# A change to a kernel

A Trainium2 kernel in raw Bass. Each change is traced through the code before it is run; then its result is given, and at the end why.

## The inputs

From the reference program:

~~~python
kernel_name = 'mk_hybrid_d1_jaxref_r4_43a904'
~~~

The reference program's inputs, by name, type and shape:

~~~text
L0_attn_a_x: float32 [2, 1024, 512]
L0_attn_a_W_qkv: float32 [1536, 512]
L0_attn_a_b_qkv: float32 [1536]
L0_attn_a_W_out: float32 [512, 512]
L0_attn_a_b_out: float32 [512]
L0_attn_b_w_qkv: float32 [512, 1536]
L0_attn_b_b_qkv: float32 [1536]
L0_attn_b_w_proj: float32 [512, 512]
L0_attn_b_b_proj: float32 [512]
L0_ffn_w_gate: float32 [2048, 512]
L0_ffn_w_up: float32 [2048, 512]
L0_ffn_w_down: float32 [512, 2048]
~~~

## The kernel

This version passes the check below. Parts that the changes do not touch are left out, as marked.

~~~python
from contextlib import ExitStack
import concourse.bass as bass
from concourse import mybir
F32 = mybir.dt.float32
F32R = mybir.dt.float32r
BF16 = mybir.dt.bfloat16
ALU = mybir.AluOpType
ACT = mybir.ActivationFunctionType
P = 128
BATCH, TOKENS, DIM, HIDDEN, HEADS = 2, 1024, 512, 2048, 16
LAYERS = 2
HEAD = DIM // HEADS
# ... lines 13 to 24 left out
BLOCKS = HIDDEN // BLOCK
STEPS = BLOCKS * CHUNKS
LAST = BATCH * LAYERS - 1
STAGE_BEFORE = 18
QUAD_FIRST, QUAD_LAST = 2, BLOCKS - 2
QUADS = QUAD_LAST - QUAD_FIRST + 1
QUAD_STEPS = range(2 * QUAD_FIRST, 2 * QUAD_LAST + 2)
PRODUCTS = ("m1", "m7", "m6", "m5", "m3", "m4", "m2")
OUTPUTS = ((1, 1), (0, 1), (1, 0), (0, 0))
KEPT = ("m1", "m6", "m5")
ADDED = ((1, 1), (1, 0), (0, 0))
ROWS_BEHIND = ("m7", "m6", "m6", "m5")
ROW_STEPS = (*range(2 * QUAD_FIRST), *(2 * b + 1 - c for b in range(QUAD_FIRST, QUAD_LAST) for c in range(2)),
             *range(2 * QUAD_LAST, STEPS))
SLOT = 1024
V_SLOTS, QK_SLOT0, WO_SLOT0, FFN_SLOT0 = (0, 1), 2, 2 + GROUPS, 4 + GROUPS
SLOTS = FFN_SLOT0 + 3 * BLOCKS
SPLIT_BEFORE = {1: QK_SLOT0 + 2, 2: QK_SLOT0 + 3, 3: WO_SLOT0, 4: WO_SLOT0 + 1, 5: FFN_SLOT0, 7: FFN_SLOT0 + 1}
LOAD_BESIDE = {1: WO_SLOT0, 2: WO_SLOT0 + 1, 3: FFN_SLOT0, 4: FFN_SLOT0 + 1, 6: FFN_SLOT0 + 2}
PLACES = 5
LENT_PLACES = (0, 1)
ATTN_PLACES = (2, 4, 3, 3, 2, 4, 3, 2)
FFN_PLACES = (4, 1, 0, 3, 2)
AHEAD = QK_SLOT0 + 1
DIFF_STEPS = (2, 3)
DIFFS_AT = FFN_SLOT0 + 5
def place(i):
    return ATTN_PLACES[i] if i < FFN_SLOT0 else FFN_PLACES[(i - FFN_SLOT0) % PLACES]
def slot_before(i):
    return max((j for j in range(i) if place(j) == place(i)), default=None)
def unit(u):
    return u // CHUNKS, u % CHUNKS
def narrow(u, j):
    return j >= key_tiles(u) - 2
def key_tiles(u):
    return CT * (unit(u)[1] + 1)
def downs_after(s):
    return {0: (0,), 1: ()}.get(s, (s - 1,))
EARLY = {1: 2, 3: 12, 5: 9, 7: 12}
def score_tiles(u):
    tiles = [("s1", u + 1, s) for s in range(GH * CT)][EARLY.get(u + 1, 0):]
    ahead = [("s1", u + 2, s) for s in range(EARLY.get(u + 2, 0))]
    return tiles + ahead[:1] + [("mt", u + 1)] + ahead[1:]
SIDE_UNITS = (2, *range(3, UNITS, 2))
RING_VALUES = 2
SIDE_ORDER = ([("v", t) for t in range(RING_VALUES, TT)] + [(w, u) for u in SIDE_UNITS for w in "qk"]
# ... lines 71 to 77 stand in the diff
        if 0 <= u < UNITS - 2 and u + 2 not in SIDE_UNITS:
            yield from (("q", u + 2), ("k", u + 2))
        yield from score_tiles(u)
    yield from (*(("op", t) for t in range(CT)), ("ln2", 0), ("ln2", 1))
def ring_order():
    yield from (("ln1", 0), ("ln1", 1))
    yield from attention_ring()
    yield from (("gu", 0, 0), ("gu", 0, 1), ("ln2", 2), ("ln2", 3))
# ... lines 86 to 92 stand in the diff
def ring_parts():
    for name in attention_ring():
        if name[0] in "qk":
            yield from ((name, part) for part in PROJECT_PARTS)
        elif name[0] not in ("op", "ln2"):
            yield name, None
    yield from ((("op", t), part) for t, part in OUT_STEPS)
    yield from ((("ln2", r), None) for r in range(2))
OUT_STEPS = ((0, OUT_PARTS[0]), (1, OUT_PARTS[0]), (0, OUT_PARTS[1]), (1, OUT_PARTS[1]), (2, (0, 4)), (3, (0, 4)))
ACT_PARTS = (("q", 0), ("k", 0), ("ln1", 2), ("ln1", 3), *((w, u) for u in range(1, UNITS) for w in "qk"),
             ("ln2", 0), ("ln2", 1))
def side_parts():
    for name in SIDE_ORDER:
        if name[0] == "v":
            yield from ((name, (k, k + 1)) for k in range(KT))
        elif name[0] != "op":
            yield from ((name, part) for part in PROJECT_PARTS)
def weighed(u, j):
# ... lines 111 to 147 stand in the diff
RING_USES = len(RING)
assert RING_USES % 2 == 0 and SLOTS % 2 == 0
J_BASE = [sum(key_tiles(v) for v in range(u)) for u in range(UNITS)]
KEY_STEPS = sum(key_tiles(u) for u in range(UNITS))
S2_STEPS = GH * KEY_STEPS
ROWS = STEPS * CT
HID_TILES = STEPS * BT
# ... lines 155 to 161 stand in the diff
    return SUMMED.index(u) * GH * CT + s
SUM_TILES = len(SUMMED) * GH * CT
def block_kernel(nc, x_in, attn_w, ffn_w, qk_bias, row_bias, out):
    with ExitStack() as ctx:
        def sb(name, shape, dt=F32):
            return ctx.enter_context(nc.sbuf_tensor(name, shape, dt))
        def sem(name):
            return ctx.enter_context(nc.semaphore(name))
        x = sb("x", [P, TT, DIM])
        xt_hi = sb("xt_hi", [P, KT, TOKENS], F32R)
        xt_lo = sb("xt_lo", [P, KT, TOKENS], F32R)
        v_at = nc.sbuf_base
        v = sb("v", [P, TT, DIM])
        diff_hi = nc.alloc_sbuf_tensor_at("diff_hi", [P, 4, 2, CHUNK], F32R, offset=v_at)
        attn_at = nc.sbuf_base
        attn = sb("attn", [P, GROUPS, TOKENS])
        diff_lo = nc.alloc_sbuf_tensor_at("diff_lo", [P, 4, 2, CHUNK], F32R, offset=attn_at)
        area_at = nc.sbuf_base
        area = sb("area", [P, K_BUFS + Q_BUFS + PLACES - len(LENT_PLACES), 2 * SLOT], F32R)
        area_f32 = nc.alloc_sbuf_tensor_at("area_f32", [P, K_BUFS, 2 * SLOT], F32, offset=area_at)
        kq_stack = area[:, 0:K_BUFS + Q_BUFS, :].rearrange("p b (h n) -> p b h n", h=GH)
        k_stack = kq_stack[:, 0:K_BUFS, :, :]
        q_stack = kq_stack[:, K_BUFS:, :, :]
        h_parts = q_stack[:, 0:2, :, :].rearrange("p b (s t) n -> p b s t n", s=2)
        prob = sb("prob", [P, PROB_BUFS, GH, CHUNK])
        silu = prob[:, 0, 0:2, :]
        kq_at = nc.sbuf_base
        kq_parts = sb("kq_parts", [P, 4, CHUNK], F32R)
        xt_late = nc.alloc_sbuf_tensor_at("xt_late", [P, KT, CHUNK], F32, offset=kq_at)
        mask_row = sb("mask_row", [P, TOKENS], BF16)
        xn = sb("xn", [P, 2, DIM])
        sum_out = xn[:, :, :].bitcast(BF16)
        w_stage = sb("w_stage", [P, 2, SLOT])
        masked = sb("masked", [P, MASKED_BUFS, TOKENS])
        row_sum = sb("row_sum", [P, GH * CT])
        row_log = sb("row_log", [P, GH * CT])
        row_inv = sb("row_inv", [P, GH * CT])
        table_out = sb("table_out", [1, 1])
        recip = sb("recip", [P, CHUNK])
        diff_f32 = attn[:, :, :].rearrange("p i (k n) -> p i k n", k=2)
        kept = {"m1": prob[:, 0, 2:4, :], "m6": prob[:, 1, 2:4, :], "m5": xn}
        bias_rows = sb("bias_rows", [P, 2, DIM])
        bias_qk = sb("bias_qk", [P, 2, GROUPS])
        ident = sb("ident", [P, P])
        ones = sb("ones", [P, HEAD])
        row_max = sb("row_max", [P, 2, GH * CT])
# ... lines 208 to 265 left out
        def staged_tile(t):
            return masked[:, t // 2, t % 2 * DIM:(t % 2 + 1) * DIM] if t < 2 * MASKED_BUFS else prob[:, PROB_BUFS - 1, t - 2 * MASKED_BUFS, :]
# ... lines 268 to 338 left out
        def _(sp):
# ... lines 340 to 342 left out
                j = i % SLOTS
                src = attn_src[j] if j < FFN_SLOT0 else ffn_w[j - FFN_SLOT0]
                sp.dma_start(w_stage[:, j % 2, :], src).then_inc(w_loaded[j % 2], 16)
            def load_biases(layer):
                sp.dma_start(bias_qk[:, :, :], qk_bias[layer]).then_inc(bias_loaded, 16)
                for r in range(2):
                    sp.dma_start(bias_rows[:, r, :], row_bias[layer, r:r + 1, :].to_broadcast([P, DIM])
                                 ).then_inc(bias_loaded, 16)
            def stack_qk(it, u, h):
                if h == 0:
                    if u in SIDE_UNITS:
                        sp.wait_ge(side_taken, side_done(it, ("k", u)))
                    else:
                        sp.wait_ge(ring_drained, drained(it, ("k", u)))
                    if u >= Q_BUFS:
                        sp.wait_ge(s2_full, it * S2_STEPS + GH * J_BASE[u - Q_BUFS + 1])
                kb, qb = k_buffer(u), K_BUFS + q_buffer(u)
                rows = slice(h * HEAD, (h + 1) * HEAD)
                for n, (k, q) in enumerate(STACKED):
                    src = parts_of(u)[rows, k:q + 1:q - k, :].bitcast(F32)
                    dst = kq_stack[n * HEAD:(n + 1) * HEAD, kb:qb + 1:qb - kb, h, :].bitcast(F32)
                    sp.dma_start(dst, src).then_inc(kq_stacked[u % 2][h], 16)
            def stack_max(it, u):
                sp.wait_ge(ring_drained, drained(it, ("mt", u)))
                for r, part in ((3 * HEAD, nm_hi), (3 * HEAD + 1, nm_lo)):
                    row = q_stack[r:r + 1, q_buffer(u), :, :].rearrange("p h (t n) -> p (h t) n", n=P)
                    sp.dma_start(row.bitcast(F32), part[:, :].bitcast(F32)).then_inc(max_stacked[u % 2], 16)
            def load_x(batch, c):
                for t in range(c * CT, (c + 1) * CT):
                    sp.dma_start(x[:, t, :], x_in[batch, t * P:(t + 1) * P, :]).then_inc(x_loaded[c], 16)
            def stage_x(it, batch):
                sp.wait_ge(row_summed, it * SUM_TILES + SUM_TILES + MASKED_BUFS)
                sp.wait_ge(pv_done, it * KEY_STEPS + KEY_STEPS)
                for t in range(TT):
                    sp.dma_start(staged_tile(t), x_in[batch, t * P:(t + 1) * P, :]).then_inc(x_staged[t // CT], 16)
            load_x(0, 0)
            for i in range(2):
                load_weights(i, None, attn_w[0])
            load_x(0, 1)
            load_biases(0)
            for i in range(2, AHEAD):
                load_weights(i, None, attn_w[0])
            for b in range(BATCH):
                for layer in range(0, LAYERS):
                    it = b * LAYERS + layer
                    own, other = attn_w[layer], attn_w[1 - layer]
                    stacks = iter([(u, h) for u in range(UNITS) for h in range(GH)])
                    maxima = iter(range(UNITS))
                    loads = iter(range(AHEAD, FFN_SLOT0 + 4))
                    for what in "".join(SP_ORDER):
                        if what == "k":
                            u, h = next(stacks)
                            stack_qk(it, u, h)
                        elif what == "m":
                            stack_max(it, next(maxima))
                        else:
                            load_weights(next(loads), it, own)
                    if it < LAST:
                        sp.wait_ge(out_bias_added, it * TT + TT)
                        load_biases(1 - layer)
                    for i in range(FFN_SLOT0 + 4, SLOTS + (AHEAD if it < LAST else 0)):
                        if i == STAGE_BEFORE and it < LAST and first_layer(it + 1):
                            stage_x(it, b + 1)
                        load_weights(i, it, own if i < SLOTS else other)
                for c in range(CHUNKS):
                    for n in range(CT + AFTER_STORE):
                        if n < CT:
                            t = c * CT + n
                            sp.wait_ge(rows_drained, rows_taken(b * LAYERS + LAYERS, t - TT))
                            sp.dma_start(out[b, t * P:(t + 1) * P, :], x[:, t, :]).then_inc(x_stored[t], 16)
                        if n >= AFTER_STORE and b < BATCH - 1:
                            t = c * CT + n - AFTER_STORE
                            sp.wait_ge(x_stored[t], b * 16 + 16)
                            sp.dma_start(x[:, t, :], x_in[b + 1, t * P:(t + 1) * P, :]).then_inc(x_loaded[c], 16)
            for s in x_loaded:
                sp.wait_ge(s, 16 * CT * BATCH)
            for s in x_staged:
                sp.wait_ge(s, 16 * CT * (BATCH - 1))
            for s in x_stored:
                sp.wait_ge(s, 16 * BATCH)
            for s in w_loaded:
                sp.wait_ge(s, 16 * (BATCH * LAYERS * SLOTS // 2))
            sp.wait_ge(bias_loaded, 48 * BATCH * LAYERS)
        @block.gpsimd
        def _(pool):
            def split_weights(it, i):
                j = i % SLOTS
                n = it * SLOTS + i
                pool.wait_ge(w_loaded[j % 2], (it * (SLOTS // 2) + i // 2 + 1) * 16)
                b, part = divmod(j - FFN_SLOT0, 3)
                if part < 2 and QUAD_FIRST <= b <= QUAD_LAST:
                    quad_sums(it, b, part, w_stage[:, j % 2, :])
                    s_split(it, b, part)
                before = slot_before(j)
                if i >= SLOTS:
                    before = max(q for q in range(SLOTS) if place(q) == place(j))
                if before is not None:
                    after = last_product(before)
                    if after[0] == "product":
# ... lines 442 to 512 left out
            def mask_probs(it, u, d):
                step = J_BASE[u] + key_tiles(u) - CT + d
                pool.wait_ge(prob_ready, it * S2_STEPS + GH * (step + 1))
                tile = prob[:, step % PROB_BUFS, :, d * P:(d + 1) * P]
                pool.affine_select(out=tile, in_=tile, compare_op=ALU.is_ge, fill=0.0, base=0,
                                   pattern=[[0, GH], [1, P]], channel_multiplier=-1).then_inc(mask_done, 1)
            def add_out_bias(it, t):
                if t == 0:
                    pool.wait_ge(bias_loaded, it * 48 + 48)
                if t % CT == 0:
                    if first_layer(it):
                        pool.wait_ge(x_loaded[t // CT], (it // LAYERS + 1) * (16 * CT))
                    pool.wait_ge(xn_ready, it * 2 * TT + t + CT)
                pool.tensor_tensor(x[:, t, :], x[:, t, :], bias_rows[:, 1, :], ALU.add).then_inc(out_bias_added, 1)
            def split_attn(it, u):
                g, c = unit(u)
                cols = slice(c * CHUNK, (c + 1) * CHUNK)
                pool.wait_ge(side_full, side_done(it, ("k", UNITS - 1)))
                pool.wait_ge(attn_ready, it * UNITS + u + 1)
                pool.tensor_scalar(xt_hi[:, g, cols], attn[:, g, cols], 1.0, 0.0, ALU.mult, ALU.add
                                   ).then_inc(attn_hi_done, 1)
                pool.wait_ge(attn_hi_done, it * (UNITS - 1) + u + 1)
                pool.tensor_tensor(xt_lo[:, g, cols], attn[:, g, cols], xt_hi[:, g, cols].bitcast(F32), ALU.subtract
                                   ).then_inc(attn_split, 1)
            pool.memset(ident[:, :], 0.0).then_inc(const_ready, 1)
            pool.memset(mask_row[:, :], 0.0).then_inc(const_ready, 1)
            pool.memset(minus_half[:, :], -0.5).then_inc(const_ready, 1)
            pool.wait_ge(const_ready, 3)
            pool.affine_select(out=ident[:, :], in_=ident[:, :], compare_op=ALU.not_equal, fill=1.0, base=0,
                               pattern=[[-1, P]], channel_multiplier=1).then_inc(const_ready, 1)
            tri = mask_row[:, TOKENS - P:TOKENS]
            pool.affine_select(out=tri, in_=tri, compare_op=ALU.is_ge, fill=-3e38, base=0,
                               pattern=[[-1, P]], channel_multiplier=1).then_inc(const_ready, 1)
            pool.wait_ge(const_ready, CONSTS)
            pool.memset(k_stack[3 * HEAD:3 * HEAD + 2, 1:, :, :].bitcast(F32), 1.0).then_inc(ones_ready, 1)
            pool.wait_ge(ones_ready, 1)
            inverse_deviation(0, 0, 0)
            pool.wait_ge(xn_ready, CT)
            for i in V_SLOTS:
                hi, lo = w_part(i, slice(0, SLOT))
                pool.wait_ge(w_hi_done, i + 1)
                pool.tensor_tensor(lo, w_stage[:, i, :], hi.bitcast(F32), ALU.subtract).then_inc(w_split, 1)
            for i in range(len(V_SLOTS), AHEAD):
                split_weights(0, i)
            def iteration(it):
                pool.wait_ge(w_split, it * SLOTS + AHEAD)
                pool.wait_ge(rows_drained, rows_taken(it - 1, ROWS - 1))
                pool.memset(k_stack[3 * HEAD:3 * HEAD + 2, 0, :, :].bitcast(F32), 1.0).then_inc(ones_ready, 1)
                pool.wait_ge(ones_ready, 2 * it + 2)
                splits = iter((AHEAD, *range(QK_SLOT0 + 2, FFN_SLOT0 + 3)))
                masks = iter([(u, d) for u in range(UNITS) for d in range(CT)])
                biased = iter(range(TT))
                attended = iter(range(UNITS - 1))
                deviations = iter(((0, 1), (1, 0), (1, 1)))
                for what in "".join(POOL_ORDER):
                    if what == "w":
                        split_weights(it, next(splits))
                    elif what == "m":
                        mask_probs(it, *next(masks))
                    elif what == "b":
                        add_out_bias(it, next(biased))
                    elif what == "a":
                        split_attn(it, next(attended))
                    else:
                        inverse_deviation(it, *next(deviations))
                pool.wait_ge(xn_ready, it * 2 * TT + 2 * TT)
                for i in range(FFN_SLOT0 + 3, SLOTS + (2 if it < LAST else 0)):
                    if i == DIFFS_AT:
                        pool.wait_ge(ring_drained, drained(it, ("ln2", 3)))
                        for n in range(6):
                            diff_sum(it, n)
                    split_weights(it, i)
                if it == LAST:
                    return
                pool.wait_ge(product_full, products(it, QUAD_LAST, "m3", 1))
                pool.wait_ge(w_split, it * SLOTS + SLOTS + 2)
                pool.memset(k_stack[3 * HEAD:3 * HEAD + 2, 1:, :, :].bitcast(F32), 1.0).then_inc(ones_ready, 1)
                pool.wait_ge(ones_ready, 2 * it + 3)
                inverse_deviation(it + 1, 0, 0)
                for i in range(SLOTS + 2, SLOTS + AHEAD):
                    split_weights(it, i)
            for it in range(BATCH * LAYERS):
                iteration(it)
        @block.scalar
        def _(act):
            def xt_to_hi(it, name):
                r = name[1]
                act.wait_ge(ring_full, full(it, name))
                src = buffer_of(name)[:, :, :].rearrange("p t (k n) -> p k t n", n=P)
                dst = xt_hi[:, :, 2 * r * P:(2 * r + 2) * P].rearrange("p k (t n) -> p k t n", n=P)
                if name in (("ln2", 2), ("ln2", 3)):
                    late = xt_late[:, :, 2 * (r - 2) * P:2 * (r - 1) * P].rearrange("p k (t n) -> p k t n", n=P)
                    act.activation(late, src, ACT.Copy)
                act.activation(dst, src, ACT.Copy).then_inc(xt_hi_ready, 1)
            def iteration(it):
                def qk_to_hi(u, w):
                    g, _ = unit(u)
                    wait_projected(act.wait_ge, it, u, w)
                    if u >= 2 and w == 0:
                        before = u - 1 if u > 2 else 0
                        for h in range(GH):
                            act.wait_ge(kq_stacked[before % 2][h], stacked(it, before, len(STACKED)))
                    elif u == 0 and w == 0:
                        act.wait_ge(bias_loaded, it * 48 + 48)
                    act.activation(parts_of(u)[:, 2 - 2 * w, :], projected(u, w), ACT.Identity,
                                   bias=bias_qk[:, w, g:g + 1]).then_inc(qk_hi_ready, 1)
                def exps(u, j, heads):
                    step = J_BASE[u] + j
                    off = max(0, j - CT * unit(u)[1]) * P
                    if heads[0] == 0 and step >= PROB_BUFS:
                        act.wait_ge(pv_done, it * KEY_STEPS + step - PROB_BUFS + 1)
                    if narrow(u, j):
                        for h in heads[::2]:
                            act.wait_ge(s2_full, it * S2_STEPS + GH * step + h + 2)
                            src = scores_at(u, j, h, 2).rearrange("p (h n) -> p h n", h=2)
                            act.activation(prob[:, step % PROB_BUFS, h:h + 2, off:], src, ACT.Exp,
                                           scale=SCALE).then_inc(prob_ready, 2)
                        return
                    for h in heads:
                        act.wait_ge(s2_full, it * S2_STEPS + GH * step + h + 1)
                        act.activation(prob[:, step % PROB_BUFS, h, off:], scores_at(u, j, h), ACT.Exp,
# ... lines 634 to 646 left out
                def row_sums(u, t):
                    act.wait_ge(ring_drained, drained(it, ("s1", u, t)))
                    k = tile_index(u, t)
                    tile = masked[:, k % MASKED_BUFS, 0:(CT + t % CT + 1) * P]
                    act.activation(tile, tile, ACT.Exp, bias=row_max[:, u % 2, t:t + 1], scale=-1.0,
                                   accum_out=row_sum[:, t:t + 1]).then_inc(row_summed, 1)
                def row_logs(u):
                    act.wait_ge(row_summed, it * SUM_TILES + tile_index(u, GH * CT - 1) + 1 + MASKED_BUFS)
                    act.activation(row_log[:, :], row_sum[:, :], ACT.Ln).then_inc(log_done, 1)
                    act.wait_ge(log_done, shifts(it, u))
                    act.activation(row_inv[:, :], row_log[:, :], ACT.Exp, scale=-1.0).then_inc(inverse_done, 1)
                def silus(s, t):
                    n = s * BT + t
                    act.wait_ge(ring_full, full(it, ("gu", s, t)))
                    if n >= 2:
                        before = s - 1 if s - 1 not in QUAD_STEPS else QUAD_STEPS[0] - 1
                        act.wait_ge(ring_drained, drained(it, ("gu", before, t)))
                    act.activation(silu[:, n % 2, :], buffer_of(("gu", s, t))[:, 0, :], ACT.Silu
                                   ).then_inc(silu_ready, 1)
                def diff_to_hi(i):
                    act.wait_ge(diff_step, it * 6 + (1, 3, 4, 6)[i])
                    act.activation(diff_hi[:, i, :, :], diff_f32[:, i, :, :], ACT.Copy
                                   ).then_inc(diff_hi_done, 1)
                def keep(b, m, w):
                    if b > QUAD_FIRST:
                        act.wait_ge(h_ready, low_count(it, b - 1, ADDED[("m5", "m6", "m1").index(m)]))
                    act.wait_ge(product_full, products(it, b, m, w))
                    act.activation(kept[m][:, w, :], quad_bank("x", w), ACT.Copy).then_inc(product_kept, 1)
                def quad_silu(b, which):
                    if which in ADDED:
                        act.wait_ge(sum_taken, added(it, b, which, 0))
                        src = dst = kept_of(which)[:, 0, :]
                    else:
                        act.wait_ge(product_full, products(it, b, "m3", 0))
                        if b > QUAD_FIRST:
                            act.wait_ge(h_ready, low_count(it, b - 1, which))
                        src, dst = quad_bank("x", 0), recip[:, :]
                    act.activation(dst, src, ACT.Silu).then_inc(silu_ready, 1)
                def hidden_hi(s, t):
                    if s >= 2:
                        act.wait_ge(rows_full, it * ROWS + row_at(s - 2, CT - 1) + 1)
                    act.wait_ge(hidden_done, it * HID_TILES + s * BT + t + 1)
                    act.activation(h_parts[:, s % 2, 0, t, :], buffer_of(("gu", s, t))[:, 1, :], ACT.Copy
                                   ).then_inc(h_hi_done, 1)
                def quad_hi(b, which):
                    t, c = which
                    act.wait_ge(rows_full, it * ROWS + row_at(2 * b - 2 + c, CT - 1) + 1)
                    act.wait_ge(hidden_done, h_count(it, b, which))
                    act.activation(h_parts[:, c, 0, t, :], up_of(which), ACT.Copy).then_inc(h_hi_done, 1)
                weights = iter([(u, j, heads) for u in range(UNITS) for j in range(key_tiles(u))
                                for heads in (((0, 1), (2, 3)) if narrow(u, j) else ((0,), (1,), (2,), (3,)))])
                rows = iter([(u, t) for u in SUMMED for t in range(GH * CT)])
                parts = iter(ACT_PARTS)
                units = iter(range(UNITS))
                for what in "".join(ACT_ORDER):
                    if what == "e":
                        exps(*next(weights))
                    elif what == "r":
                        u_sum, t = next(rows)
                        row_sums(u_sum, t)
                        if t == GH * CT - 1:
                            row_logs(u_sum)
                    elif what == "o":
                        evacuate(next(units))
                    else:
                        name = next(parts)
                        if name[0] in "qk":
                            qk_to_hi(name[1], "qk".index(name[0]))
                        else:
                            xt_to_hi(it, name)
                load_table(ACT.Silu)
                for t in range(BT):
                    silus(0, t)
                    hidden_hi(0, t)
                xt_to_hi(it, ("ln2", 2))
                xt_to_hi(it, ("ln2", 3))
                for s in range(1, QUAD_STEPS[0]):
                    for t in range(BT):
                        silus(s, t)
                        hidden_hi(s, t)
                        if s in (1, 2):
                            diff_to_hi((s - 1) * BT + t)
                for b in range(QUAD_FIRST, QUAD_LAST + 1):
                    for m in KEPT:
                        for w in range(2):
                            keep(b, m, w)
                    for which in OUTPUTS:
                        quad_silu(b, which)
                        quad_hi(b, which)
                for s in range(QUAD_STEPS[-1] + 1, STEPS):
                    for t in range(BT):
                        silus(s, t)
                        hidden_hi(s, t)
                if it < LAST:
                    act.preload_act_table_set(EXP_TABLE)
                    xt_to_hi(it + 1, ("ln1", 0))
                    xt_to_hi(it + 1, ("ln1", 1))
            def load_table(func):
                act.activation(table_out[:, :], ident[0:1, 0:1], func)
            act.wait_ge(const_ready, CONSTS)
            act.preload_act_table_set(EXP_TABLE)
            for i in V_SLOTS:
                act.wait_ge(w_loaded[i], 16)
                act.activation(w_part(i, slice(0, SLOT))[0], w_stage[:, i, :], ACT.Copy).then_inc(w_hi_done, 1)
            xt_to_hi(0, ("ln1", 0))
            xt_to_hi(0, ("ln1", 1))
# ... lines 753 to 755 left out
        def _(dve):
            dve.memset(ones[:, :], 1.0).then_inc(ring_drained, RING_CREDIT)
            dve.memset(row_max[:, :, :], 0.0).then_inc(rows_drained, ROWS_CREDIT)
            dve.memset(row_sum[:, :], 1.0).then_inc(row_summed, MASKED_BUFS)
# ... lines 760 to 802 left out
            def iteration(it):
# ... lines 804 to 820 left out
                def maximum(u, s):
# ... lines 822 to 825 left out
                    if u in SUMMED:
                        k = tile_index(u, s)
                        dve.wait_ge(row_summed, it * SUM_TILES + k + 1)
                        dve.tensor_tensor_reduce(
                            out=masked[:, k % MASKED_BUFS, 0:keys], in0=src[:, 0:keys],
# ... lines 831 to 907 left out
                    if which in ADDED:
                        dve.wait_ge(sum_taken, added(it, b, which, 1))
                    else:
                        dve.wait_ge(product_full, products(it, b, "m3", 1))
                    dve.wait_ge(silu_ready, h_count(it, b, which))
                    gate = kept_of(which)[:, 0, :] if which in ADDED else recip[:, :]
                    dve.tensor_tensor(up_of(which), gate, up_of(which), ALU.mult).then_inc(hidden_done, 1)
                def quad_lo(b, which):
                    t, c = which
                    dve.wait_ge(h_hi_done, h_count(it, b, which))
                    dve.tensor_tensor(h_parts[:, c, 1, t, :], up_of(which), h_parts[:, c, 0, t, :].bitcast(F32),
                                      ALU.subtract).then_inc(h_ready, 1)
                def quad_block(b):
                    add_rows(2 * b - 1)
                    if b > QUAD_FIRST:
                        add_rows(2 * b - 2, range(2))
                    quad_add(b, (1, 1), 0)
                    quad_add(b, (1, 1), 1)
                    quad_multiply(b, (1, 1))
                    if b > QUAD_FIRST:
                        add_rows(2 * b - 2, range(2, CT))
                    quad_lo(b, (1, 1))
                    quad_multiply(b, (0, 1))
                    quad_lo(b, (0, 1))
                    for which in ((1, 0), (0, 0)):
                        quad_add(b, which, 0)
                        quad_add(b, which, 1)
                        quad_multiply(b, which)
                        quad_lo(b, which)
                def hidden_parts(s, t):
                    hidden_product(s, t)
                    hidden_lo(s, t)
                def hidden_product(s, t):
                    n = s * BT + t
                    dve.wait_ge(silu_ready, it * HID_TILES + n + 1)
                    up = buffer_of(("gu", s, t))[:, 1, :]
                    dve.tensor_tensor(up, silu[:, n % 2, :], up, ALU.mult).then_inc(hidden_done, 1)
                def hidden_lo(s, t):
                    n = s * BT + t
                    up = buffer_of(("gu", s, t))[:, 1, :]
                    dve.wait_ge(h_hi_done, it * HID_TILES + n + 1)
                    dve.tensor_tensor(h_parts[:, s % 2, 1, t, :], up, h_parts[:, s % 2, 0, t, :].bitcast(F32),
                                      ALU.subtract).then_inc(ring_drained, 1)
                taken = iter(attention_ring())
                side = iter(SIDE_ORDER)
                norms = iter((*(("stats", t) for t in range(CT, TT)), ("variance", 0), ("pair", 0, 2), ("pair", 0, 3),
                              ("variance", 1), ("pair", 1, 0), ("pair", 1, 1)))
                inverse = iter([(u, n) for u in PLAIN for n in range(RECIPS)])
                shifted = iter(SUMMED)
                for what in "".join(DVE_ORDER):
                    if what == "m":
                        name, *which = next(taken)
                        if name == "s1":
                            maximum(*which)
                        elif name == "mt":
                            split_max(*which)
                        elif name == "v":
                            take_v(*which)
                        elif name == "op":
                            add_projected(*which)
                        elif name in "qk":
                            qk_to_lo(*which, "qk".index(name))
                        else:
                            xt_to_lo(it, int(name[2]) - 1, *which)
                    elif what == "q":
                        name, which = next(side)
                        if name == "v":
                            take_v(which)
                        else:
                            qk_to_lo(which, "qk".index(name))
                    elif what == "n":
                        name, *which = next(norms)
                        if name == "stats":
                            late_stats(it, *which)
                        elif name == "variance":
                            chunk_variance(it, *which, 1 - which[0])
                        else:
                            normalise_pair(it, *which)
                    elif what == "h":
                        shift(next(shifted))
                    elif what == "r":
                        v_unit, n = next(inverse)
                        recip_part(v_unit, n)
                        if n == RECIPS - 1:
                            normalise_attn(v_unit)
                    else:
                        split_last()
                for t in range(CT, TT):
                    add_projected(t)
                chunk_variance(it, 1, 1)
                normalise_pair(it, 1, 2)
                normalise_pair(it, 1, 3)
                hidden_parts(0, 0)
                hidden_parts(0, 1)
                xt_to_lo(it, 1, 2)
                xt_to_lo(it, 1, 3)
                add_rows(0)
                for s in range(1, QUAD_STEPS[0]):
                    for t in range(BT):
# ... lines 1007 to 1039 left out
        def _(pe):
# ... lines 1041 to 1051 left out
            def iteration(it):
# ... lines 1053 to 1070 left out
                def value_part(t, k):
                    if k == 0:
# ... lines 1073 to 1076 left out
                        else:
                            pe.wait_ge(ring_drained, drained(it, ("ln1", 3)))
                        pe.wait_ge(ring_drained, drained(it, ("ln1", t // 2)))
# ... lines 1080 to 1087 left out
                def project(u, w, ks):
                    g, c = unit(u)
                    if ks[0] == 0:
# ... lines 1091 to 1096 left out
                        if w == 0:
                            pe.wait_ge(ring_drained, drained(it, ("ln1", 2 * c + 1)))
# ... lines 1099 to 1148 left out
                def weigh(u, j, what):
# ... lines 1150 to 1153 left out
                    if what == "values":
# ... lines 1155 to 1164 left out
                    if u in SUMMED and what == "sums":
                        return
                    for h in range(GH):
                        rows = slice(h * HEAD, (h + 1) * HEAD)
                        dst, a = ((out_bank, v[:, j, g * P + h * HEAD:g * P + (h + 1) * HEAD]) if what == "values"
                                  else (den_bank, ones[:, :]))
                        ins = pe.matmul(dst[rows, off:], a, prob[:, step % PROB_BUFS, h, off:], start=j == 0,
                                        stop=j == key_tiles(u) - 1, tile_position=(0, h * HEAD))
                    if what == "sums" or u in SUMMED:
# ... lines 1174 to 1252 left out
                    def summed(i):
                        part = s_parts(b, w)
                        return [(part[:, 0, i, k * P:(k + 1) * P], part[:, 1, i, k * P:(k + 1) * P]) for k in range(2)]
                    def tokens(j, c):
                        return [xt_part(2 * j + k, slice(c * CHUNK, (c + 1) * CHUNK)) for k in range(2)]
                    def differences(i):
                        return [(diff_hi[:, i, k, :], diff_lo[:, i, k, :]) for k in range(2)]
                    a, n, role = {"m1": (direct(0, 0), tokens(0, 0), "x"), "m2": (direct(0, 1), tokens(1, 0), "z"),
                                  "m3": (summed(3), tokens(1, 1), "x"), "m4": (direct(1, 1), differences(3), "y"),
                                  "m5": (summed(0), differences(1), "x"), "m6": (summed(1), differences(2), "x"),
                                  "m7": (summed(2), differences(0), "y")}[m]
                    if m == "m1":
                        pe.wait_ge(w_split, it * SLOTS + FFN_SLOT0 + 3 * b + w + 1)
                        if b == QUAD_FIRST:
                            pe.wait_ge(rows_drained, rows_taken(it, row_at(2 * b - 2, w)))
                        else:
                            pe.wait_ge(h_ready, low_count(it, b - 1, (0, 1)))
                    elif m == "m7":
                        if b == QUAD_FIRST:
                            pe.wait_ge(diff_ready, it * 4 + 1)
                            pe.wait_ge(ring_drained, drained(it, ("gu", 2 * b - 1, 0)))
                        else:
                            pe.wait_ge(h_ready, low_count(it, b - 1, (1, 0)))
                    elif m == "m2":
                        pe.wait_ge(h_ready, low_count(it, b, (1, 1)))
                    elif m == "m4":
                        if b == QUAD_FIRST:
                            pe.wait_ge(diff_ready, it * 4 + 4)
                        pe.wait_ge(sum_taken, added(it, b, (1, 1), w))
                    else:
                        if b == QUAD_FIRST and m != "m3":
                            pe.wait_ge(diff_ready, it * 4 + 3)
                        pe.wait_ge(product_kept, kept_count(it, b, {"m6": "m1", "m5": "m6", "m3": "m5"}[m], w))
                    three(quad_bank(role, w), [(*p, *q) for p, q in zip(a, n)], m in ("m1", "m2", "m7"),
                          more=m not in ("m1", "m2", "m7")).then_inc(product_full, 1)
                def quad_block(b):
                    late = [(2 * b - 1, t) for t in range(CT)]
                    rows = [late[0:2], late[2:4], [(2 * b - 2, 0), (2 * b - 2, 1)], [(2 * b - 2, 2), (2 * b - 2, 3)]]
                    if b == QUAD_FIRST:
                        rows = [[one] for one in late]
                    for m in PRODUCTS:
                        for w in range(2):
                            product(b, m, w)
                        for behind, some in zip(ROWS_BEHIND, rows):
                            for s, t in some if behind == m else ():
                                down_row(s, t)
                score = iter([(u, j, h) for u in range(UNITS) for j in range(key_tiles(u)) for h in range(GH)])
                group = iter([(u, j, kinds) for u in range(UNITS) for j in range(key_tiles(u)) for kinds in weighed(u, j)])
                in_ring = iter(ring_parts())
                beside = iter(side_parts())
                for what in "".join(ORDER):
                    if what == "s":
                        scores_t(*next(score))
                    elif what == "v":
                        u, j, kinds = next(group)
                        for kind in kinds:
                            weigh(u, j, kind)
                    elif what == "p":
                        (name, which), part = next(beside)
                        if name == "v":
                            value_part(which, part[0])
                        else:
                            project(which, "qk".index(name), range(*part))
                    else:
                        (name, *which), part = next(in_ring)
                        if name == "s1":
                            scores(*which)
                        elif name == "mt":
                            transpose_max(*which)
                        elif name == "v":
                            for k in range(KT):
                                value_part(*which, k)
                        elif name == "op":
                            project_out(*which, range(*part))
                        elif name in "qk":
                            project(*which, "qk".index(name), range(*part))
                        else:
                            transpose_pair(it, int(name[2]) - 1, *which)
                for groups in (BUT_LAST, LAST_GROUP):
                    for t in range(CT, TT):
                        project_out(t, groups)
                gate_up(0, 0)
                gate_up(0, 1)
                for t in range(BT):
                    transpose_pair(it, 1, 2 + t)
                    down(0, range(t, t + 1))
                for s in range(1, QUAD_STEPS[0]):
                    for t in range(BT):
                        gate_up(s, t)
                    for d in downs_after(s):
                        down(d)
                for b in range(QUAD_FIRST, QUAD_LAST + 1):
                    quad_block(b)
                for t in range(BT):
                    gate_up(STEPS - 2, t)
                    down(STEPS - 4 + t)
                down(STEPS - 2)
                for t in range(BT):
                    gate_up(STEPS - 1, t)
                down(STEPS - 1, range(1))
# ... lines 1353 to 1393 left out
~~~

## The check

Each version is built for the chip and then run in the instruction-level simulator with its race detector on. The run must end, and the outputs must be finite and agree with the reference within bounds. A version can fail by a data race, a semaphore race, a deadlock, NaN or inf, wrong values, a read of memory that it has not written, or a refusal by the build. The simulator fills memory that was never written with NaN and refuses most reads of bytes that still belong to an earlier tile. The race detector takes semaphore waits and drains, with what follows from them, as order. Queue order serves between TensorE's matmuls and transposes, except in the row-tile case below; on another engine it does not order a compute instruction's write after an earlier compute instruction's read, whatever the distance. It also counts as data races, when nothing orders them, two engines on one PSUM bank and 32-partition quadrant, reads included; two matmuls from different row tiles of one tiling mode into one bank and quadrant; and two Pool instructions in which different Q7 cores both read or both write the same 16 partitions, the cores being counted from each operand's start partition. A wait on an engine's compute instruction covers its earlier compute instructions. Most reads of SBUF or PSUM bytes last written under another tensor's name are refused, padding included.

## Change 1, to the kernel above

~~~diff
--- before.py
+++ after.py
@@ -71,7 +71,7 @@
               + [("op", t) for t in range(CT, TT)])
 SIDE = {name: n for n, name in enumerate(SIDE_ORDER)}
 SIDE_USES = len(SIDE)
-HEAD_OF_RING = (("q", 0), ("k", 0), ("v", 0), ("v", 1), ("ln1", 2), ("ln1", 3), ("q", 1), ("k", 1))
+HEAD_OF_RING = (("v", 0), ("v", 1), ("q", 0), ("k", 0), ("ln1", 2), ("ln1", 3), ("q", 1), ("k", 1))
 def attention_ring():
     yield from HEAD_OF_RING
     for u in range(-1, UNITS - 1):
@@ -86,7 +86,7 @@
     yield from (("gu", s, t) for s in range(1, STEPS) for t in range(BT) if s not in QUAD_STEPS)
 RECIPS = 8
 AFTER_STORE = 2
-PROB_BUFS = 2
+PROB_BUFS = 3
 SUMMED = (3, 5)
 PROJECT_PARTS = ((0, 2), (2, 4))
 OUT_PARTS = ((0, 3), (3, 4))
@@ -111,37 +111,37 @@
     return (("values", "sums"),) if narrow(u, j) or u in SUMMED or (u, j) in MERGED else (("values",), ("sums",))
 MERGED = ()
 ORDER = (
-    "pppppfffffffpfpppppfffffpppffpfpfpffpfpfpffpfpfpfpffpffpffpf",
-    "ssfpfssfssfsfsvsfsssfvffvvfsfvfsspffspffpff",
-    "ssvffsspfsfsvsfsfvffssvfssvfssvfssfvffssvfssfvssffvfssvssfssfvvsffsssv",
-    "ssfffsffssvffssfvfsspsssvvvfssfpffssvf",
-    "sspssffvfssfpfssfvffssvsfsffsfsfsfsvssffssvssffssvfssfssvssfssfv",
-    "ssffffsfsvsfsfsvfsfvsffvvsssppffpssssffvf",
-    "ssfvfsfsfsfpfssvsfsfsfvfsfsfsfsvfsfsfssfvsfsfsfssvsssffssssvfssf",
-    "svsfsfsvsfsfssfvvfssssvvssssv",
-    "ssfssvsfssvssvvssvssfsfssvvssvvssfssfssvvssssvvssssfvvf",
+    "ffffffppffpppppffffppfpffpfpfpfpfpfppfpffppfpfpffppfpffpffpffpf",
+    "ssfsfssfsfsvfsfvsfsssfvfsssfvvffpsffpff",
+    "svsfsfpfsfspfsfsvfssvfsfsvsfsfsfsfvssffsvsffssvvvsffssvsfsssfvvsssfsfvvvf",
+    "ssfsfsffssfvsfssfsfvspspfsfsvffssvffpff",
+    "ssfpssffvsfsfvsffsffsfsfsfsfvfsfvfsfvsfsfssfsfsfsffssvsssffssssvssfvff",
+    "ssvvfsspsppssvvfsfpsssffsvsfssfsvf",
+    "ssffvsffsfsfsvffssffvsfsfvsfsfssfssfsvsffssvsfsfsvsssffssssvss",
+    "sfsfsvsfsvsfsfsvvfssssfssssv",
+    "ssvvvssfssvssvssvssffssvssvssfssfssvvvvvssfssssfssssvvvv",
 )
 ACT_ORDER = (
     "xxxxxxx",
-    "eexeeeeeeeeexe",
-    "eeeeoeeexeeeeeeeeereereererereereerreer",
-    "eerrrxexeeoerererreeee",
-    "eeeexeeoxeeeeeeeeeereeeereereereereerrr",
-    "exerxeeoereererrrrreeexe",
-    "eeeoeexeeeeeeeeeeeeeeeeeeeeeee",
-    "eeeeeeoeeeeee",
-    "eeeeoeeeeeeeeeeeeeeeeeeeeeeeeoxx",
+    "eexeeeeeeeeee",
+    "eoeexeeeexeeeeeeeereeerereerereerreereerr",
+    "eeorxeerxeeerrerreeexe",
+    "eexeeeeeeoeereerrerrereeereerexerxeeeerereerr",
+    "eereeroereeexeeexe",
+    "eeeeeeoeeeeeeeeeeeeeeeeeeeeee",
+    "eeeeeoeeeeeee",
+    "eeoeeeeeeeeeeeeeeeeeeeeeeeeexeox",
 )
 DVE_ORDER = (
-    "mnnnnmnmnnmmmqmqmmqmmmmqmmmmmmmmqmqmmmmmmmqmmmqmmmmmmmmmmmmmmmmmmqmmrmqmmmmmmmmmmrmrmmrmmmmmrrrmrmmmmrmr"
-    "hmrmrrrmmrmrmmmmqmmqmrmmmmmrmrmmrrmmmrmmmrmrmmmmmmmmmhmmmmmmmmmqrmmrqrmrmmrmmrmmrmmmmmmmrmmmmmmmmmmrrrrr"
+    "nmnnmnnnmnmmmqmmmqmmmmmqmmmmmmmqmmqqmmmmmqmmmmmqmmmmmmmmmmmmmmmmrmqmrmmrqmmrmmmmrmmmmmmmrrmmmmrmrrmrrrmm"
+    "mmmhmmrrmmmmqmmmrmqmmmmmmmmmmmmmrmmmrrrmrmmmmmmrrmmrmhmmmmqmmmqmmmmmmmmrmmrmrmmmrmmrrmmrmmrmmmmmmmmrrrrr"
     "rrrmmmmnnnrrrrrrrrlmm",
 )
 POOL_ORDER = (
-    "dbbwmmmbmmwmmbmmmmmwmmmbwmmmmmwbaaawammmambmmmbamammdmmwdw",
+    "bbdwbwwmmmbbmwbmbmmmmmmmmmmmmmmmawaawammammmmwmmabamdmmmwd",
 )
 SP_ORDER = (
-    "klkkklkklkkmkkkkmkkmkkkklkmkkkklmkklkkkmkkklmlkml",
+    "lkkklkklkkkmkkkmkllkkmkkkkkkmklkkkmkkkkmkkkmklmll",
 )
 LOW_LAST_STEP = 1
 RING = {name: n for n, name in enumerate(ring_order())}
@@ -155,7 +155,7 @@
 K_BUFS, Q_BUFS = 4, 3
 PLACE_AT = (0, *range(K_BUFS + Q_BUFS - 1, K_BUFS + Q_BUFS + PLACES - len(LENT_PLACES)))
 STACKED = ((0, 2), (0, 3), (1, 2))
-MASKED_BUFS = 3
+MASKED_BUFS = 2
 EXP_TABLE = "natural_log_exp_and_others"
 PLAIN = tuple(u for u in range(UNITS) if u not in SUMMED)
 def tile_index(u, s):
~~~

### Trace

1. The diff, hunk by hunk.
   - `HEAD_OF_RING`: v 0 and v 1 move ahead of q 0 and k 0. This touches ring indices 2 to 5 and the order of DVE's `taken`.
   - `PROB_BUFS` 2 to 3: `prob`, the `step % PROB_BUFS` slots, the `pv_done` distance, and `staged_tile`.
   - `ORDER`, `ACT_ORDER`, `DVE_ORDER`, `POOL_ORDER`, `SP_ORDER`: new interleavings of the same work on five queues.
   - `MASKED_BUFS` 3 to 2: `masked`, the `row_summed` credit, and `staged_tile`.

2. Constants. HEAD = 32. The stacked rows are 3 * HEAD plus two and `ATTN_PLACES` has eight entries for FFN_SLOT0 = 4 + GROUPS, so GROUPS = 4, GH = 4, UNITS = 8, CT = 4. `key_tiles` is 4 or 8, so KEY_STEPS = 48 and SUM_TILES = 32.

3. Space, in bytes per partition.
   - Five 16384-byte tensors (`x`, `xt_hi`, `xt_lo`, `v`, `attn`) give 81920, and `area` at 10 x 8192 gives 81920.
   - `prob` is 24576, `kq_parts` 8192, `mask_row` 2048, `xn` 4096, `w_stage` 8192, `masked` 8192.
   - `recip` is 2048, `bias_rows` 4096, and the printed small ones about 1000.
   - The sum is near 226,280, against 229,376 of active SRAM. Growth is 4096. The passing version already stands near 222,180, above the 208 KiB left after a DMA scratch, so that carveout is not what bounds this kernel. Lines 208 to 265 hold more tensors and are left out, so the total cannot be closed. At most about 3 KB remains for them.

4. Does `staged_tile` still land in free memory? With MASKED_BUFS = 2, tiles 0 to 3 go to `masked` and tiles 4 to 7 to `prob[:, 2, 0..3, :]`, index at most 3. `silu` and `kept` use slots 0 and 1 only. `stage_x` waits on `pv_done` at it * 48 + 48 and `row_summed` at it * 32 + 34, which covers all earlier users. The next iteration's exps of step 2 write slot 2 with no `pv_done` wait. ACT first takes seven `x` parts, among them `("ln1", 3)`, whose `ring_full` follows the normalisation of tiles 6 and 7. The staged rows are therefore consumed by then, and this place holds.

5. `masked` reuse. DVE waits for `row_summed` at it * 32 + k + 1 with a credit of 2, so k - 1 sums are done before tile k overwrites the buffer of k - 2. At it = 1, k = 0 the value 33 means 31 sums, which includes k = 30, the last user of buffer 0. Ordered.

6. Ring head. q 0 moves from ring index 2 to 4 and v 0 from 4 to 2, so parities stay. `ring_parts`, `taken` and `RING` all derive from the same tuple, and `ACT_PARTS` keeps q 0, k 0, ln1 2, ln1 3. DVE's start `nmnnmnnnmnmm` gives stats 4, v 0, stats 5, stats 6, v 1, stats 7, variance 0, pair 2, q 0, pair 3, k 0, ln1 2. Every pair precedes its own transpose. Nothing is wrong here.

7. SP counts. `l` appears 9 times (slots 3 to 11), `m` 8 times, and `k` is 3+2+3+3+1+2+6+1+3+4+3+1 = 32. All match the iterators.

8. Pool, the `w` entries. `splits` yields 3, 4, 5, 6, ... `POOL_ORDER` begins `bbdwbwwmmmbbwbmb`, so w1 = slot 3, w2 = slot 4, w3 = slot 5. Three masks follow (unit 0, d = 0, 1, 2), then b 3 and b 4, then w4 = slot 6, and only later the fourth mask, unit 0, d = 3. The old order reached slot 6 after 15 masks.

9. What does each of these splits wait for? `before = slot_before(j)` and `last_product(before)` hold a place until its last reader is done. `ATTN_PLACES` is (2, 4, 3, 3, 2, 4, 3, 2).
   - Slot 3, place 3, follows slot 2: group 0, last used by k 1.
   - Slots 4 and 5 follow slots 0 and 1: the value weights, last used by v 7.
   - Slot 6, place 3, follows slot 3: group 1, so units 2 and 3. Its last product is the k projection of unit 3.

10. When does PE issue those? `side_parts` gives v 2 to v 7 as p 1 to 24, q 2 and k 2 as p 25 to 28, q 3 as p 29 and 30, k 3 as p 31 and 32. The first string of `ORDER` has runs of p of 2, 5, 2, 1, five singles, 2, 1, 2, 1, 1, 2, 1, 1, 1, 1, giving 28. v 7 is thus inside the first string, before any `v` entry, and w2 and w3 are free to finish. The second string has two more, giving 30. The third string, `svsfsfpfsfsp...`, holds p 31 and p 32 after its first `v`.

11. Which group is that `v`? For unit 0, `weighed` gives two entries for j = 0, two for j = 1, and one each for j = 2 and j = 3 (`narrow`). The second string, `ssfsfssfsfsvfsfvsfsssfvfsssfvvffpsffpff`, has five: j = 0 values, j = 0 sums, j = 1 values, j = 1 sums, j = 2. The `v` in the third string is the sixth, `weigh(0, 3, ...)`. By then 17 scores are issued, more than the 16 it needs, so the reading is consistent.

12. Does `weigh(0, 3)` need the fourth mask? `mask_probs(it, 0, 3)` works on step 0 + 4 - 4 + 3 = 3 and zeroes the masked part (key after query) of the diagonal block of that probability tile, which the matmul reads as `prob[:, step % PROB_BUFS, h, off:]`. The wait itself is in left out lines 1150 to 1164, but `mask_done` has to gate this read for correct values.

13. The cycle. PE stands at `weigh(0, 3)`, waiting for mask 4. Pool has done masks 1 to 3 and stands at `split_weights(0, 6)`, waiting for k 3's product so that place 3 may be overwritten. PE issues k 3 at p 31 and 32, behind `weigh(0, 3)` in its own stream. MATMULs stay in program order by the Trainium skill's TensorE page, and Pool's stream is in order too, so neither can pass. Could the load of slot 6 free it? No: the load does not produce k 3. Could the total of p be misread? Strings 4, 5 and 6 hold 3, 1 and 4 more, and 32 + 8 = 40 = 24 + 16, so the count agrees.

14. If the hidden part did not wait for the last product, slot 6's split would overwrite group 1's weights before k 3 reads them, which would be a race instead. The visible call to `last_product(before)` speaks for the wait.

15. Weighing. The buffer changes look sound in the printed lines. The space total is close but not shown to exceed the limit. The cycle between Pool's early slot 6 split and PE's late k 3 arises in iteration 0 on every schedule. The forecast is a deadlock.

Verdict before the run: it deadlocks (chance of passing: 12 in 100).

### Result

The version passed the check. It also gave the right result on a Trainium2 chip.

## Why change 1 passed

A near version read memory that it had not written, or went out of bounds:

~~~text
RuntimeError: Attempt to read data for sbuf tensor xt_hi (id: 7) accessed memory that's uninitialized
~~~

From that version to this one (the hunks that bear on the fault; 6 others are left out):

~~~diff
--- before.py
+++ after.py
@@ -102,6 +102,4 @@
 ACT_PARTS = (("q", 0), ("k", 0), ("ln1", 2), ("ln1", 3), *((w, u) for u in range(1, UNITS) for w in "qk"),
              ("ln2", 0), ("ln2", 1))
-def it_order(it, order):
-    return "".join(order)
 def side_parts():
     for name in SIDE_ORDER:
@@ -113,9 +111,37 @@
     return (("values", "sums"),) if narrow(u, j) or u in SUMMED or (u, j) in MERGED else (("values",), ("sums",))
 MERGED = ()
-ORDER = {}
-ACT_ORDER = {}
-DVE_ORDER = {}
-POOL_ORDER = {}
-SP_ORDER = {}
+ORDER = (
+    "ffffffppffpppppffffppfpffpfpfpfpfpfppfpffppfpfpffppfpffpffpffpf",
+    "ssfsfssfsfsvfsfvsfsssfvfsssfvvffpsffpff",
+    "svsfsfpfsfspfsfsvfssvfsfsvsfsfsfsfvssffsvsffssvvvsffssvsfsssfvvsssfsfvvvf",
+    "ssfsfsffssfvsfssfsfvspspfsfsvffssvffpff",
+    "ssfpssffvsfsfvsffsffsfsfsfsfvfsfvfsfvsfsfssfsfsfsffssvsssffssssvssfvff",
+    "ssvvfsspsppssvvfsfpsssffsvsfssfsvf",
+    "ssffvsffsfsfsvffssffvsfsfvsfsfssfssfsvsffssvsfsfsvsssffssssvss",
+    "sfsfsvsfsvsfsfsvvfssssfssssv",
+    "ssvvvssfssvssvssvssffssvssvssfssfssvvvvvssfssssfssssvvvv",
+)
+ACT_ORDER = (
+    "xxxxxxx",
+    "eexeeeeeeeeee",
+    "eoeexeeeexeeeeeeeereeerereerereerreereerr",
+    "eeorxeerxeeerrerreeexe",
+    "eexeeeeeeoeereerrerrereeereerexerxeeeerereerr",
+    "eereeroereeexeeexe",
+    "eeeeeeoeeeeeeeeeeeeeeeeeeeeee",
+    "eeeeeoeeeeeee",
+    "eeoeeeeeeeeeeeeeeeeeeeeeeeeexeox",
+)
+DVE_ORDER = (
+    "nmnnmnnnmnmmmqmmmqmmmmmqmmmmmmmqmmqqmmmmmqmmmmmqmmmmmmmmmmmmmmmmrmqmrmmrqmmrmmmmrmmmmmmmrrmmmmrmrrmrrrmm"
+    "mmmhmmrrmmmmqmmmrmqmmmmmmmmmmmmmrmmmrrrmrmmmmmmrrmmrmhmmmmqmmmqmmmmmmmmrmmrmrmmmrmmrrmmrmmrmmmmmmmmrrrrr"
+    "rrrmmmmnnnrrrrrrrrlmm",
+)
+POOL_ORDER = (
+    "bbdwbwwmmmbbmwbmbmmmmmmmmmmmmmmmawaawammammmmwmmabamdmmmwd",
+)
+SP_ORDER = (
+    "lkkklkklkkkmkkkmkllkkmkkkkkkmklkkkmkkkkmkkkmklmll",
+)
 LOW_LAST_STEP = 1
 RING = {name: n for n, name in enumerate(ring_order())}
@@ -673,5 +699,5 @@
                 parts = iter(ACT_PARTS)
                 units = iter(range(UNITS))
-                for what in it_order(it, ACT_ORDER):
+                for what in "".join(ACT_ORDER):
                     if what == "e":
                         exps(*next(weights))
@@ -1275,5 +1301,5 @@
                 in_ring = iter(ring_parts())
                 beside = iter(side_parts())
-                for what in it_order(it, ORDER):
+                for what in "".join(ORDER):
                     if what == "s":
                         scores_t(*next(score))
~~~

The near version's order tables are empty: `ORDER = {}`, `ACT_ORDER = {}`, and so on. Its `it_order` returns `"".join(order)`, an empty string, so no attention letter runs.

Before the loop, `xt_to_hi(0, ("ln1", 0))` and `xt_to_hi(0, ("ln1", 1))` write columns 0 to 511 of `xt_hi`. Columns 512 to 1023 first come from `("ln1", 2)` and `("ln1", 3)`, reached only through `ACT_ORDER`. `split_attn` is also reached only through letters. The loops after the letters remain, among them `for t in range(CT, TT): project_out(t, groups)`. Its read of the late token columns is the likely one in the message, which names `xt_hi` but no instruction.

The passing version fills the tables. Its `"xxxxxxx"` takes the first seven `ACT_PARTS`, both late pairs included, so those columns are written. The rule, write before read, comes from the message and the check.

The buffer changes also hold. `MASKED_BUFS` sets both the credit and the modulus, so tile k waits for the sum of k - 2. `staged_tile` puts tiles 4 to 7 in `prob` slot 2, behind full `pv_done` and `row_summed` counts. The run confirms that the five queues advance together. In the printed `POOL_ORDER` the fourth `m` stands before the `w` of slot 6, so Pool never holds that mask back behind slot 6's split.

The trace in hindsight. Step 13 went wrong, and step 15 called the cycle between `weigh(0, 3)` and `split_weights(0, 6)` certain "on every schedule". The cycle needs slot 6's `w` to stand before Pool's fourth `m`. Step 8 misread the string: the printed `POOL_ORDER` begins `bbdwbwwmmmbbmwbmb`, with an `m` between `bb` and the fourth `w`, and step 8 dropped it. So the fourth mask, unit 0, d = 3, precedes slot 6's split, and step 13's claim that Pool has done only masks 1 to 3 there is false. `weigh(0, 3)` gets its mask, PE proceeds to p 31 and p 32, and the split of slot 6 can then follow. `masks` needs 32 entries and `splits` 8; totalling `m` as steps 7 and 13 totalled `k`, `l` and `p` would have exposed a dropped letter.

Steps 12 and 14 supplied the mask wait and the last-product wait from need and a call's name, which cannot support certainty. Recounts agree for p (28, 30, 32, total 40) and for the space sum of about 226,280 bytes. Steps 4 to 6 close real risks. The passing version has no deadlock.

To carry over. When order strings for several in-order queues are replaced, total every letter against its iterator and check each letter's prefix position before claiming a cross-queue cycle. One misplaced letter can create or remove it.
